# A change to a kernel

A Trainium2 kernel in Tile. Each change is traced through the code before it is run; then its result is given, and at the end why.

## The inputs

From the reference program:

~~~python
kernel_name = 'mk_pixart_seq_d1_seqx_r4_5fe24f'
~~~

The reference program's inputs, by name, type and shape:

~~~text
x: float32 [16, 256, 256]
cond_1024: float32 [16, 256]
ctx_1024: float32 [16, 256, 256]
L0_xcond_W_mod: float32 [256, 1536]
L0_xcond_b_mod: float32 [1536]
L0_xcond_W_qkv: float32 [256, 768]
L0_xcond_b_qkv: float32 [768]
L0_xcond_W_proj: float32 [256, 256]
L0_xcond_b_proj: float32 [256]
L0_xcond_W_qc: float32 [256, 256]
L0_xcond_b_qc: float32 [256]
L0_xcond_W_kvc: float32 [256, 512]
L0_xcond_b_kvc: float32 [512]
L0_xcond_W_cproj: float32 [256, 256]
L0_xcond_b_cproj: float32 [256]
L0_xcond_W_mlp1: float32 [256, 1024]
L0_xcond_b_mlp1: float32 [1024]
L0_xcond_W_mlp2: float32 [1024, 256]
L0_xcond_b_mlp2: float32 [256]
~~~

## The kernel

This version passes the check below.

~~~python
from collections import defaultdict
from contextlib import ExitStack
import concourse.bass as bass
import concourse.tile as tile
from concourse import mybir
from concourse.masks import make_identity
from concourse._compat import with_exitstack
F32 = mybir.dt.float32
F32R = mybir.dt.float32r
AF = mybir.ActivationFunctionType
ALU = mybir.AluOpType
AX = mybir.AxisListType
P = 128
EPS = 1e-6
@with_exitstack
def pixart_block(
    ctx: ExitStack,
    tc: tile.TileContext,
    x, cond, ctxt,
    W_mod, b_mod, W_qkv, W_proj, b_proj, W_qc, W_kvc,
    W_cproj, b_cproj, W_mlp1, W_mlp2, b_mlp2, bias_rows,
    out,
):
    nc = tc.nc
    B, N, H = x.shape
    NH = 16
    HD = H // NH
    SCALE = HD ** -0.5
    NT = N // P
    KC = H // P
    MLP = W_mlp1.shape[1]
    NF = MLP // P
    class InOrder:
        def __init__(self, eng, on):
            self.eng, self.on = eng, on
        def __getattr__(self, op):
            f = getattr(self.eng, op)
            def issue(*a, **k):
                i = f(*a, **k)
                return tc.keep_in_program_order(i) if self.on else i
            return issue
    E_ = {'L0': -16, 'L1': 1, 'S0': -7, 'A0': 0, 'T0': 1, 'H': (7, 11, 14, 15), 'S1': 5, 'A1': 7, 'L2': 9, 'T1': 9, 'S2': 32, 'AP': 23, 'DV': (0, 1), 'HP': (0, 0), 'BZ': {}, 'AV': {1: [(1, 3)], 5: [(0, 0)], 9: [(0, 1)], 13: [(0, 2)]}, 'W1P': [(-4, 4), (-4, 14), (-3, 7), (-3, 8), (-3, 12), (-3, 13), (-3, 15), (-2, 1), (-2, 11)], 'W2P': [(-2, 3), (-2, 5), (-2, 11), (-2, 13), (-1, 1), (-1, 3), (0, 0)], 'XP': 1, 'IL': 1, 'MF': 0, 'SH': 4, 'RAMP': 1, 'HA': 3, 'MP': 16, 'W': (7, 1, 0, 0), 'PRE': 'z0q first L0a L0b L0d z1kp z0k ld2 L1a first first T0t ld3 L1b z1qp first T0h T0l first one0 K0a z2kp z2qp rest K0b K0x0 L1d K0y0p L2a L2b first K0l K0l0 Q0a Q0b T1a Q0l Q0x0 Q0l0 Q0y0p Q0y1p T1b K0l1 Q0l1 K0y1p V0a K0x1p V0b K1a K1b K1p Q0x1 Q1a L2d s0.0 T2a s0.1 K1s Q1b T2p s0.4 s0.9 V1a s0.5 Q1p s0.3 V1b s0.6 K2a s0.7 s0.8 first s0.2 Q1s Q2a s0.12 m0.0 s0.13 one2 K2b s0.14 one1 Q2b s0.15 s0.11 rest s1.1', 'SL0': {0: 'Q2p s0.10', 1: 'V2a s1.0 K2p s1.4', 3: 's1.2 m0.1 s1.5', 5: 's1.7 s1.3', 7: 'rest', 8: 's1.6 s1.8 Q2s', 10: 'rest K2s s1.9 V2b', 11: 's1.10 s1.12', 12: 'm1.0 s1.11', 13: 's1.14', 15: 's1.15 s1.13'}, 'SL1': {0: 'rest', 3: 'rest', 8: 'rest', 12: 'rest'}}
    PE = InOrder(nc.tensor, True)
    ACT, DVE, POOL, SP = (InOrder(e, True) for e in (nc.scalar, nc.vector, nc.gpsimd, nc.sync))
    const = ctx.enter_context(tc.tile_pool(name="const", bufs=1))
    work = ctx.enter_context(tc.tile_pool(name="work", bufs=2))
    dram = ctx.enter_context(tc.tile_pool(name="dram", bufs=2, space=bass.MemoryType.DRAM))
    psum = ctx.enter_context(tc.tile_pool(name="psum", bufs=2, space=bass.MemoryType.PSUM))
    def ps_gen(name):
        return psum.tile([P, 512], F32, tag="gen", name=name, bufs=3)
    wz = const.tile([P, P], F32, name="wz")
    DVE.memset(wz, 0.0)
    ident = const.tile([P, P], F32, name="ident")
    make_identity(nc, ident)
    mhalf = const.tile([P, 2], F32, name="mhalf")
    POOL.memset(mhalf, -0.5)
    big = [const.tile([P, 2, 8, N], F32R, name=f"big{i}") for i in range(3)]
    vts = [const.tile([P, NT, NH, 32], F32, name=f"v{i}") for i in range(3)]
    wself = const.tile([P, 16, H], F32R, name="wself")
    ones = const.tile([8, N], F32, name="ones")
    DVE.memset(ones, 1.0)
    BMOD, BQKV, BQC, BKVC, BM1 = 0, 12, 18, 20, 24
    ct_ = work.tile([B, 2, H], F32, tag="qkh", name="c_sb", bufs=3)
    c_sb, th = ct_[:, 0], ct_[:, 1]
    SP.dma_start(c_sb, cond)
    X = {}
    def tok(ap, b):
        return ap[b].rearrange("(t p) h -> p t h", p=P)
    def load_x(b):
        X[b] = work.tile([P, NT, H], F32, tag="x", name=f"x_{b}", bufs=4)
        SP.dma_start(X[b], tok(x, b))
    load_x(0)
    brow = const.tile([32, P], F32, name="brow")
    SP.dma_start(brow, bias_rows)
    def stage(w_ap, c0, name, tag="pt", bufs=10):
        t = work.tile([P, KC, H], F32, tag=tag, name=name, bufs=bufs)
        SP.dma_start(t, w_ap[:, c0:c0 + H].rearrange("(k p) c -> p k c", p=P))
        return t
    def split(hi, lo, src, eng=POOL, hp=0):
        (DVE, POOL, ACT)[E_['HP'][hp]].tensor_copy(hi, src) if E_['HP'][hp] < 2 else ACT.copy(hi, src)
        eng.tensor_tensor(lo, src, hi, ALU.subtract)
    def wtile(name, c):
        return [const.tile([P, KC, c], F32R, name=f"{name}{s}") for s in ("h", "l")]
    Wq, Wk, Wv, Wp = [[wself[:, 4 * i:4 * i + 2], wself[:, 4 * i + 2:4 * i + 4]] for i in range(4)]
    Wqc = wtile("wqc", H)
    Wkc, Wvc, Wcp = wtile("wkc", H), wtile("wvc", H), wtile("wcp", H)
    cpT = const.tile([P, 12, B], F32, name="cpT")
    bqkv = const.tile([P, 6, B], F32, name="bqkv")
    sc1 = const.tile([P, 2, 2, B], F32, name="sc1")
    bT = const.tile([P, 32], F32, name="bT")
    sT = const.tile([P, KC, B], F32, name="sT")
    cb = const.tile([P, H], F32, name="cb")
    gd = dram.tile([B, 4, H], F32, name="gd", bufs=1)
    cd = dram.tile([1, H], F32, name="cd", bufs=1)
    def cols(dst, src, rhs, bias, name):
        pst = ps_gen(f"ps_{name}")
        n = 0
        for w in src:
            for t in range(w.shape[2] // P):
                for k in range(KC):
                    PE.matmul(pst[:, n * B:(n + 1) * B], w[:, k, t * P:(t + 1) * P], rhs[:, k],
                              start=(k == 0), stop=(k == KC - 1))
                n += 1
        DVE.tensor_tensor(dst, pst[:, :n * B].rearrange("p (n b) -> p n b", b=B),
                          bias.unsqueeze(2).to_broadcast([P, n, B]), ALU.add)
    def cols_wide(dst, w, lhs, bias, name):
        row = work.tile([B, H], F32, tag="xg", name=f"row_{name}")
        pst = ps_gen(f"ps_{name}")
        for k in range(KC):
            PE.matmul(pst[:B, :H], lhs[:, k], w[:, k], start=(k == 0), stop=(k == KC - 1))
        ACT.copy(row, pst[:B, :H])
        yield
        pst = ps_gen(f"psc_{name}")
        for n in range(KC):
            PE.transpose(pst[:, n * B:(n + 1) * B], row[:, n * P:(n + 1) * P], ident[:B, :B])
        DVE.tensor_tensor(dst, pst[:, :KC * B].rearrange("p (n b) -> p n b", b=B),
                          bias.unsqueeze(2).to_broadcast([P, KC, B]), ALU.add)
    def busy(n):
        if n == 0:
            return
        pst = psum.tile([P, 2, N], F32, tag="o", name="ps_warm", bufs=1)
        for _ in range(n):
            PE.matmul(pst[:, 0, :P], wz, wz, start=True, stop=True)
    def setup_first():
        wm = {c: stage(W_mod, c * H, f"wmod{c}") for c in (1, 0)}
        wk, wq = stage(W_qkv, H, "wk_f"), stage(W_qkv, 0, "wq_f")
        load_x(1)
        wv = stage(W_qkv, 2 * H, "wv_f")
        dummy = const.tile([P, 2], F32, name="dummy")
        ACT.activation(dummy, mhalf, AF.Tanh)
        ACT.activation(th, c_sb, AF.Tanh, scale=0.5)
        DVE.scalar_tensor_tensor(th, th, 1.0, c_sb, ALU.add, ALU.mult)
        DVE.tensor_scalar(th, th, 0.5, None, ALU.mult)
        for v in vts:
            POOL.memset(v[:, :, :, HD:], 1.0)
        yield
        busy(E_['W'][0])
        pst = ps_gen("ps_silu")
        for k in range(KC):
            PE.transpose(pst[:, k * B:(k + 1) * B], th[:, k * P:(k + 1) * P], ident[:B, :B])
        ACT.copy(sT.rearrange("p k b -> p (k b)"), pst[:, :KC * B])
        pst = ps_gen("ps_brow")
        PE.transpose(pst[:, :32], brow, ident[:32, :32])
        ACT.copy(bT, pst[:, :32])
        busy(E_['W'][1])
        ACT.copy(Wk[0], wk)
        POOL.tensor_tensor(Wk[1], wk, Wk[0], ALU.subtract)
        scale = cols_wide(cpT[:, 2:4], wm[1], sT, bT[:, BMOD + 2:BMOD + 4], "scale")
        shift = cols_wide(cpT[:, 0:2], wm[0], sT, bT[:, BMOD:BMOD + 2], "shift")
        next(scale)
        ACT.copy(Wq[0], wq)
        POOL.tensor_tensor(Wq[1], wq, Wq[0], ALU.subtract)
        next(shift)
        busy(E_['W'][2])
        yield
        next(scale, None)
        DVE.tensor_scalar(sc1[:, 0], cpT[:, 2:4], 1.0, None, ALU.add)
        yield
        next(shift, None)
        busy(E_['W'][3])
        yield
        cols(bqkv[:, 2:4], [wk], cpT, bT[:, BQKV + 2:BQKV + 4], "bk")
        yield
        cols(bqkv[:, 0:2], [wq], cpT, bT[:, BQKV:BQKV + 2], "bq")
        ACT.copy(Wv[0], wv)
        DVE.tensor_tensor(Wv[1], wv, Wv[0], ALU.subtract)
        yield
        cols(bqkv[:, 4:6], [wv], cpT, bT[:, BQKV + 4:BQKV + 6], "bv")
    def setup_rest():
        gA, bb = [work.tile([B, 2, H], F32, tag="pt", name=n, bufs=10) for n in ("gA", "bb")]
        bc = const.tile([1, H], F32, name="bc")
        wg, wp = stage(W_mod, 2 * H, "wga", "g", 4), stage(W_proj, 0, "wp_f", "g", 4)
        wkc, wqc = stage(W_kvc, 0, "wkc_f", "g", 4), stage(W_qc, 0, "wqc_f", "g", 4)
        wvc, wcp = stage(W_kvc, H, "wvc_f", "x1", 4), stage(W_cproj, 0, "wcp_f", "x1", 4)
        SP.dma_start(bb[:, 0], b_mod[2 * H:3 * H].partition_broadcast(B))
        SP.dma_start(bb[:, 1], b_proj.partition_broadcast(B))
        SP.dma_start(bc, b_cproj.partition_broadcast(1))
        yield
        pst = ps_gen("ps_ga")
        for k in range(KC):
            PE.matmul(pst[:B, :H], sT[:, k], wg[:, k], start=(k == 0), stop=(k == KC - 1))
        DVE.tensor_tensor(gA[:, 0], pst[:B, :H], bb[:, 0], ALU.add)
        yield
        pst = ps_gen("ps_pb")
        for k in range(KC):
            PE.matmul(pst[:B, :H], bqkv[:, 4 + k], wp[:, k], start=(k == 0), stop=(k == KC - 1))
        DVE.tensor_tensor(gA[:, 1], pst[:B, :H], bb[:, 1], ALU.add)
        DVE.tensor_tensor(gA[:, 1], gA[:, 1], gA[:, 0], ALU.mult)
        SP.dma_start(gd[:, 0:2], gA)
        yield
        split(Wp[0], Wp[1], wp)
        yield
        split(Wkc[0], Wkc[1], wkc)
        yield
        split(Wqc[0], Wqc[1], wqc)
        yield
        split(Wvc[0], Wvc[1], wvc)
        yield
        pst = ps_gen("ps_cb")
        for k in range(KC):
            PE.matmul(pst[:1, :H], bT[:, BKVC + 2 + k:BKVC + 3 + k], wcp[:, k],
                      start=(k == 0), stop=(k == KC - 1))
        DVE.tensor_tensor(bc, pst[:1, :H], bc, ALU.add)
        SP.dma_start(cd, bc)
        SP.dma_start(cb, cd[0].partition_broadcast(P))
        split(Wcp[0], Wcp[1], wcp)
    class Box:
        pass
    def layernorm(src, name):
        o = Box()
        def stats():
            o.st = work.tile([P, NT, 6], F32, tag="bnst", name=f"st_{name}")
            for t in range(NT):
                DVE.bn_stats(o.st[:, t], src()[:, t])
        def rstd():
            o.mv = work.tile([P, NT, 2], F32, tag="bnmv", name=f"mv_{name}")
            for t in range(NT):
                DVE.bn_aggr(o.mv[:, t], o.st[:, t])
            o.rs = work.tile([P, NT], F32, tag="rstd", name=f"rs_{name}")
            DVE.tensor_scalar(o.rs, o.mv[:, :, 1], EPS, None, ALU.add)
            POOL.tensor_tensor(o.rs, o.rs, mhalf, ALU.pow)
        def apply(eng="act"):
            o.xn = work.tile([P, NT, H], F32, tag="xn", name=f"xn_{name}")
            if eng == "act":
                nb = work.tile([P, NT], F32, tag="nb", name=f"nb_{name}")
                DVE.scalar_tensor_tensor(nb, o.mv[:, :, 0], -1.0, o.rs, ALU.mult, ALU.mult)
            for t in range(NT):
                if eng == "act":
                    ACT.activation(o.xn[:, t], src()[:, t], AF.Identity, bias=nb[:, t:t + 1],
                                   scale=o.rs[:, t:t + 1])
                else:
                    DVE.tensor_scalar(o.xn[:, t], src()[:, t], o.mv[:, t, 0:1], o.rs[:, t:t + 1],
                                      ALU.subtract, ALU.mult)
        o.steps = [stats, rstd, apply]
        return o
    def transposed(src, name, scale=None):
        o = Box()
        def turn():
            o.ps = ps_gen(f"psT_{name}")
            for f in range(KC):
                for t in range(NT):
                    PE.transpose(o.ps[:, f * N + t * P:f * N + (t + 1) * P],
                                 src()[:, t, f * P:(f + 1) * P], ident)
        def high():
            hi = work.tile([P, KC, N], F32R, tag="xTh", name=f"xTh_{name}")
            lo = work.tile([P, KC, N], F32R, tag="xTl", name=f"xTl_{name}")
            o.xT = (hi, lo)
            if scale is None:
                ACT.copy(hi.rearrange("p k n -> p (k n)"), o.ps)
            else:
                for f in range(KC):
                    ACT.activation(hi[:, f], o.ps[:, f * N:(f + 1) * N], AF.Identity, scale=scale[f])
        def low():
            hi, lo = o.xT
            if scale is None:
                DVE.tensor_tensor(lo.rearrange("p k n -> p (k n)"), o.ps,
                                  hi.rearrange("p k n -> p (k n)"), ALU.subtract)
            else:
                for f in range(KC):
                    DVE.scalar_tensor_tensor(lo[:, f], o.ps[:, f * N:(f + 1) * N], scale[f],
                                             hi[:, f], ALU.mult, ALU.subtract)
        def low_pool():
            hi, lo = o.xT
            y = work.tile([P, KC, N], F32, tag="A", name=f"y_{name}")
            for f in range(KC):
                ACT.activation(y[:, f], o.ps[:, f * N:(f + 1) * N], AF.Identity, scale=scale[f])
            POOL.tensor_tensor(lo, y, hi, ALU.subtract)
        o.parts = [turn, high, low]
        o.low_pool = low_pool
        o.steps = [lambda: (turn(), high()), low]
        return o
    def mm3(dst, W, f, xT):
        n = 0
        for k in range(KC):
            for a, b in ((W[0], xT[0]), (W[0], xT[1]), (W[1], xT[0])):
                PE.matmul(dst, a[:, k, f * P:(f + 1) * P], b[:, k],
                          start=(n == 0), stop=(n == 3 * KC - 1))
                n += 1
    def mm3_tok(dst, xT, t, W, kn=KC, start=True, stop=True):
        n = 0
        for k in range(kn):
            for a, b in ((xT[0], W[0]), (xT[0], W[1]), (xT[1], W[0])):
                PE.matmul(dst, a[:, k, t * P:(t + 1) * P], b[:, k],
                          start=(start and n == 0), stop=(stop and n == 3 * kn - 1))
                n += 1
    def to_stack(W, src, bias, dst, which, name):
        o = Box()
        lo_row = (2, 1)[which]
        def first():
            o.ps = ps_gen(f"ps_{name}")
            mm3(o.ps[:, 0:N], W, 0, src.xT)
        def second():
            mm3(o.ps[:, N:], W, 1, src.xT)
            o.hi = work.tile([P, KC, N], F32R, tag="qkh", name=f"h_{name}", bufs=3)
            for f in range(KC):
                ACT.activation(o.hi[:, f], o.ps[:, f * N:(f + 1) * N], AF.Identity, bias=bias[f])
        def low():
            o.lo = work.tile([P, KC, N], F32R, tag="qkl", name=f"l_{name}", bufs=3)
            for f in range(KC):
                DVE.scalar_tensor_tensor(o.lo[:, f], o.ps[:, f * N:(f + 1) * N], bias[f], o.hi[:, f],
                                         ALU.add, ALU.subtract)
        def low_pool():
            o.lo = work.tile([P, KC, N], F32R, tag="qkl", name=f"l_{name}", bufs=3)
            y = work.tile([P, KC, N], F32, tag="A", name=f"y_{name}")
            for f in range(KC):
                ACT.activation(y[:, f], o.ps[:, f * N:(f + 1) * N], AF.Identity, bias=bias[f])
            POOL.tensor_tensor(o.lo, y, o.hi, ALU.subtract)
        def send(f, part, q=SP):
            row = f * 64 + ((0, 3 - lo_row)[part] if part < 2 else lo_row)
            q.dma_start(dst[row:row + 4 * HD - 3:4].bitcast(F32), (o.hi if part < 2 else o.lo)[:, f].bitcast(F32))
        def send_all():
            for part in range(3):
                for f in range(KC):
                    send(f, part)
        o.send = send
        o.parts = [first, second, low]
        o.low_pool = low_pool
        o.steps = [first, second, lambda: (low(), send_all())]
        return o
    def to_v(W, src, vt, name):
        o = Box()
        def first():
            o.ps = ps_gen(f"psv_{name}")
            mm3_tok(o.ps[:, 0:H], src.xT, 0, W)
        def second():
            mm3_tok(o.ps[:, H:], src.xT, 1, W)
            ACT.copy(vt[:, :, :, 0:HD], o.ps.rearrange("p (t h i) -> p t h i", t=NT, h=NH))
        o.steps = [first, second]
        return o
    X1 = {}
    G = {}
    X2d = dram.tile([B, N, H], F32, name="x2d", bufs=1)
    def load(u):
        if u.kind == "s":
            load_x(u.b)
        else:
            u.ct = work.tile([P, NT, H], F32, tag="c", name=f"c_{u.b}")
            SP.dma_start(u.ct, tok(ctxt, u.b))
    def bc_t(ap):
        return ap.unsqueeze(1).to_broadcast([P, NT, H])
    def build_pre(u):
        b = u.b
        u.mx = None
        if u.kind == "s":
            ln = layernorm(lambda: X[b], f"s{b}")
            u.ln = [ln]
            T = transposed(lambda: ln.xn, f"s{b}", [sc1[:, 0, f, b:b + 1] for f in range(KC)])
            u.T = [T]
            u.K = to_stack(Wk, T, [bqkv[:, 2 + f, b:b + 1] for f in range(KC)], u.k, 1, f"k{b}")
            u.Q = to_stack(Wq, T, [bqkv[:, f, b:b + 1] for f in range(KC)], u.q, 0, f"q{b}")
            u.V = to_v(Wv, T, u.v, f"s{b}")
        else:
            lc = layernorm(lambda: u.ct, f"c{b}")
            lx = layernorm(lambda: X1[b], f"q{b}")
            def plus_cb():
                POOL.tensor_tensor(X1[b], X1[b], bc_t(cb), ALU.add)
            apply = lx.steps[2]
            lx.steps[2] = lambda: (apply(), plus_cb())
            u.ln = [lc, lx]
            Tc = transposed(lambda: lc.xn, f"c{b}")
            Tx = transposed(lambda: lx.xn, f"q{b}")
            u.T = [Tc, Tx]
            u.K = to_stack(Wkc, Tc, [bT[:, BKVC + f:BKVC + f + 1] for f in range(KC)], u.k, 1, f"kc{b}")
            u.Q = to_stack(Wqc, Tx, [bT[:, BQC + f:BQC + f + 1] for f in range(KC)], u.q, 0, f"qc{b}")
            u.V = to_v(Wvc, Tc, u.v, f"c{b}")
    def build_post(u):
        b, name = u.b, f"{u.kind}{u.b}"
        W = Wp if u.kind == "s" else Wcp
        o = Box()
        def begin():
            if u.kind == "c":
                return
            G[b] = work.tile([P, 2, H], F32, tag="g", name=f"g_{b}", bufs=4)
            SP.dma_start(G[b].rearrange("p a h -> p (a h)"),
                         gd[b, 0:2].rearrange("a h -> (a h)").partition_broadcast(P))
            o.xg = work.tile([P, NT, H], F32, tag="xg", name=f"xg_{b}")
            POOL.tensor_tensor(o.xg, X[b], bc_t(G[b][:, 1]), ALU.add)
        def turn(t):
            if t == 0:
                o.A = work.tile([P, NT, H], F32, tag="A", name=f"A_{name}")
            o.ps = ps_gen(f"psA{t}_{name}")
            for g in range(4):
                PE.transpose(o.ps[:, g * P:(g + 1) * P],
                             u.oT[g // 2][:, g % 2, t * P:(t + 1) * P], ident)
        def norm(t):
            pv = o.ps.rearrange("p (a r c) -> p a r c", a=8, r=2)
            rc = work.tile([P, 8, 2, 1], F32, tag="rc", name=f"rc{t}_{name}")
            DVE.reciprocal(rc, pv[:, :, :, HD:HD + 1])
            DVE.tensor_tensor(o.A[:, t].rearrange("p (r a i) -> p a r i", r=2, a=8),
                              pv[:, :, :, 0:HD], rc.to_broadcast([P, 8, 2, HD]), ALU.mult)
        aT = transposed(lambda: o.A, f"a{name}")
        def proj(t):
            if t == 0:
                o.pp = ps_gen(f"psP_{name}")
            mm3_tok(o.pp[:, t * H:(t + 1) * H], aT.xT, t, W)
        def end():
            pv = o.pp.rearrange("p (t h) -> p t h", t=NT)
            t1 = work.tile([P, NT, H], F32, tag="t1", name=f"t1_{name}")
            if u.kind == "s":
                DVE.tensor_tensor(t1, pv, bc_t(G[b][:, 0]), ALU.mult)
                X1[b] = work.tile([P, NT, H], F32, tag="x1", name=f"x1_{b}", bufs=4)
                POOL.tensor_tensor(X1[b], o.xg, t1, ALU.add)
            else:
                DVE.tensor_tensor(t1, pv, X1[b], ALU.add)
                SP.dma_start(tok(X2d, b), t1)
        u.post = [begin, lambda: turn(0), lambda: norm(0), lambda: turn(1), lambda: norm(1),
                  *aT.steps, lambda: proj(0), lambda: proj(1), end]
    def heads(g):
        return [(par, 2 * g + j) for j in range(2) for par in range(2)]
    def s_tile(u, g, par, t):
        pst = psum.tile([P, 512], F32, tag="s", name=f"s_{u.n}_{g}{par}{t}")
        for j in range(2):
            PE.matmul(pst[:, j * N:(j + 1) * N],
                      u.q[par * 64:par * 64 + 63, 2 * g + j, t * P:(t + 1) * P],
                      u.k[par * 64:par * 64 + 63, 2 * g + j, :], start=True, stop=True)
            if j == 0:
                yield
        if u.mx is None:
            u.mx = work.tile([P, 2, 2, 4, NT], F32, tag="mx", name=f"mx_{u.n}", bufs=3)
        outer = (g // 2, par) if u.halves else (par, g // 2)
        DVE.tensor_reduce(u.mx[:, outer[0], outer[1], 2 * (g % 2):2 * (g % 2) + 2, t],
                          pst.rearrange("p (j n) -> p j n", j=2), AX.X, ALU.max)
        yield
    def m_part(u, hf=None):
        mx = u.mx if hf is None else u.mx[:, hf]
        n, pairs = (32, slice(0, 8)) if hf is None else (16, slice(4 * hf, 4 * hf + 4))
        pst = ps_gen(f"psm_{u.n}_{hf}")
        PE.transpose(pst[:n, :P], mx.rearrange("p r f a t -> p (r f a t)" if hf is None else
                                               "p r a t -> p (r a t)"), ident)
        m = work.tile([n, P], F32R, tag="m", name=f"m_{u.n}_{hf}")
        ACT.mul(m, pst[:n, :P], -1.0)
        for par in range(2):
            SP.dma_start(u.q[par * 64 + 63:par * 64 + 64, pairs, :].bitcast(F32),
                         m[par * n // 2:(par + 1) * n // 2].bitcast(F32))
    def t_part(u, g, h):
        par, pair = heads(g)[h]
        pst = psum.tile([P, 512], F32, tag="st", name=f"st_{u.n}_{g}_{h}")
        for c in range(NT):
            PE.matmul(pst[:, c * N:(c + 1) * N],
                      u.k[par * 64:par * 64 + 64, pair, c * P:(c + 1) * P],
                      u.q[par * 64:par * 64 + 64, pair, :], start=True, stop=True)
            if c == 0:
                yield
        pt = work.tile([P, NT, N], F32, tag="pt", name=f"pt_{u.n}_{g}_{h}", bufs=10)
        ACT.activation(pt.rearrange("p c n -> p (c n)"), pst, AF.Exp, scale=SCALE)
        u.pt[g, h] = pt
        yield
    def in_turn(*pieces):
        for _ in range(2):
            for f in pieces:
                next(f)
    def av_part(u, g):
        if g % 2 == 0:
            u.po = psum.tile([P, 2, N], F32, tag="o", name=f"o_{u.n}_{g}", bufs=1)
        for c in range(NT):
            for h, (par, pair) in enumerate(heads(g)):
                PE.matmul(u.po[h * 32:(h + 1) * 32, g % 2], u.v[:, c, par * 8 + pair], u.pt[g, h][:, c],
                          start=(c == 0), stop=(c == NT - 1), tile_position=(0, h * 32))
        if g % 2 == 1:
            oT = work.tile([P, 2, N], F32, tag="oT", name=f"oT_{u.n}_{g}", bufs=4)
            last = u.n == nu - 1 and g == 3
            (DVE.tensor_copy if last else ACT.copy)(oT.rearrange("p g n -> p (g n)"),
                                                    u.po.rearrange("p g n -> p (g n)"))
            u.oT.append(oT)
    seq = [("s", b) for b in range(3)]
    for b in range(B):
        if b + 3 < B:
            seq.append(("s", b + 3))
        seq.append(("c", b))
    units = []
    for n, (kind, b) in enumerate(seq):
        u = Box()
        u.n, u.kind, u.b = n, kind, b
        u.qk, u.v = big[n % 3], vts[n % 3]
        u.q, u.k = u.qk[:, 0], u.qk[:, 1]
        u.oT, u.pt = [], {}
        u.ahead = 0 if n == len(seq) - 1 else min(E_['SH'], E_['RAMP'] * max(n - 1, 0))
        u.halves = u.ahead < E_['HA']
        units.append(u)
    nu = len(units)
    M = {}
    def mlp_load(b):
        m = M[b] = Box()
        m.h, m.hT = {}, {}
        m.xt = work.tile([P, NT, H], F32, tag="x", name=f"x2_{b}", bufs=4)
        SP.dma_start(m.xt, tok(X2d, b))
        m.ln = layernorm(lambda: m.xt, f"m{b}")
    def mlp_stats(b):
        M[b].ln.steps[0]()
        M[b].ln.steps[1]()
    def mlp_apply(b):
        M[b].ln.steps[2]("dve")
    def mlp_residual(b):
        m = M[b]
        m.g = work.tile([P, 2, H], F32, tag="g", name=f"gm_{b}", bufs=4)
        SP.dma_start(m.g.rearrange("p a h -> p (a h)"),
                     gd[b, 2:4].rearrange("a h -> (a h)").partition_broadcast(P))
        m.xg = work.tile([P, NT, H], F32, tag="xg", name=f"xmg_{b}")
        DVE.tensor_tensor(m.xg, m.xt, bc_t(m.g[:, 1]), ALU.add)
    def mlp_T(b):
        m = M[b]
        pst = ps_gen(f"psT_m{b}")
        for f in range(KC):
            for t in range(NT):
                PE.transpose(pst[:, f * N + t * P:f * N + (t + 1) * P],
                             m.ln.xn[:, t, f * P:(f + 1) * P], ident)
        y = work.tile([P, KC, N], F32, tag="A", name=f"xTf_m{b}")
        hi, lo = (Wkc, Wqc)[b % 2]
        for f in range(KC):
            DVE.tensor_scalar(y[:, f], pst[:, f * N:(f + 1) * N], sc1[:, 1, f, b:b + 1],
                              cpT[:, 6 + f, b:b + 1], ALU.mult, ALU.add)
        if b in E_['DV']:
            DVE.tensor_copy(hi, y)
        else:
            for f in range(KC):
                ACT.activation(hi[:, f], pst[:, f * N:(f + 1) * N], AF.Identity,
                               bias=cpT[:, 6 + f, b:b + 1], scale=sc1[:, 1, f, b:b + 1])
        DVE.tensor_tensor(lo, y, hi, ALU.subtract)
        m.xT = (hi, lo)
    NCH = NF // 2
    def mlp_first(b, c, park=None):
        tag = "st" if park is None else "s"
        ph = psum.tile([P, 2, N], F32, tag=tag, name=f"ph_{b}_{c}")
        for j in range(2):
            mm3(ph[:, j], W1, 2 * c + j, M[b].xT)
        if park is not None:
            kept = work.tile([P, 2, N], F32, tag=park[0], name=f"hk_{b}_{c}", bufs=park[1])
            for j in range(2):
                f = BM1 + 2 * c + j
                DVE.tensor_scalar(kept[:, j], ph[:, j], bT[:, f:f + 1], None, ALU.add)
            ph = kept
        M[b].h[c] = ph
    def mlp_gelu(b, c):
        ph = M[b].h.pop(c)
        hf = work.tile([P, 2, N], F32, tag="pt", name=f"hf_{b}_{c}", bufs=10)
        hh = work.tile([P, 2, N], F32R, tag="qkh", name=f"hh_{b}_{c}", bufs=3)
        hl = work.tile([P, 2, N], F32R, tag="qkl", name=f"hl_{b}_{c}", bufs=3)
        for dst in (hf, hh):
            if b == 0:
                ACT.activation(dst, ph, AF.Gelu_apprx_tanh)
                continue
            for j in range(2):
                f = BM1 + 2 * c + j
                ACT.activation(dst[:, j], ph[:, j], AF.Gelu_apprx_tanh, bias=bT[:, f:f + 1])
        POOL.tensor_tensor(hl, hf, hh, ALU.subtract)
        M[b].hT[c] = (hh, hl)
    def mlp_second(b, c):
        m = M[b]
        hT = m.hT.pop(c)
        if c == 0:
            m.po = [psum.tile([P, H], F32, tag=("s", "gen")[b % 2], name=f"po{t}_{b}", bufs=(2, 3)[b % 2])
                    for t in range(NT)]
        for t in range(NT):
            mm3_tok(m.po[t], hT, t, [W2[0][:, 2 * c:2 * c + 2], W2[1][:, 2 * c:2 * c + 2]],
                    kn=2, start=(c == 0), stop=(c == NCH - 1))
        if c == NCH - 1:
            t1 = work.tile([P, NT, H], F32, tag="t1", name=f"mt_{b}")
            for t in range(NT):
                DVE.tensor_tensor(t1[:, t], m.po[t], m.g[:, 0], ALU.mult)
            y = work.tile([P, NT, H], F32, tag="x1", name=f"y_{b}", bufs=4)
            DVE.tensor_tensor(y, m.xg, t1, ALU.add)
            SP.dma_start(tok(out, b), y)
    T_ = {'SELF': {'L': (0, 2, 4), 'T': (11, 12), 'K': (15, 18, 21), 'Q': (19, 20, 22), 'V': (23, 23)}, 'CROSS': {'L0': (1, 1, 6), 'L1': (2, 7, 12), 'T0': (11, 12), 'T1': (15, 17), 'K': (18, 18, 22), 'Q': (19, 20, 21), 'V': (22, 24)}, 'LAST': {'L0': (1, 1, 6), 'L1': (17, 17, 19), 'T0': (11, 12), 'T1': (21, 22), 'K': (15, 18, 19), 'Q': (24, 24, 25), 'V': (22, 27)}, 'POST': (3, 4, 4, 7, 7, 11, 12, 14, 14, 15), 'POSTC': (1, 3, 4, 7, 7, 11, 11, 13, 15, 15), 'FIRST': {'L0': (2, 3, 6), 'L1': (17, 18, 19), 'T0': (13, 14), 'T1': (21, 22), 'K': (17, 19, 20), 'Q': (23, 24, 25), 'V': (27, 28)}}
    W1P, W2P = E_['W1P'], E_['W2P']
    W1 = [wself[:, 8 * i:8 * i + 8].rearrange("p (k c) h -> p k (c h)", k=KC) for i in range(2)]
    W2 = [big[2][:, 0], big[2][:, 1]]
    def mlp_w1():
        wf = [stage(W_mlp1, j * H, f"w1_{j}", "x", 4) for j in range(4)]
        wm = [stage(W_mod, c * H, f"wmod{c}", "g", 4) for c in (3, 4)]
        for j, t in enumerate(wf):
            yield
            c = slice(j * H, (j + 1) * H)
            split(W1[0][:, :, c], W1[1][:, :, c], t, hp=1)
        yield
        for k in (0, 2):
            yield from cols_wide(cpT[:, 6 + k:8 + k], wm[k // 2], sT, bT[:, BMOD + 6 + k:BMOD + 8 + k], f"cpm{k}")
        DVE.tensor_scalar(sc1[:, 1], cpT[:, 8:10], 1.0, None, ALU.add)
    def mlp_w2():
        wf = []
        for j in range(4):
            wf.append(work.tile([P, 2, H], F32, tag="x", name=f"w2_{j}", bufs=4))
            SP.dma_start(wf[j], W_mlp2[j * H:(j + 1) * H].rearrange("(k p) c -> p k c", p=P))
        wgm = stage(W_mod, 5 * H, "wgm", "g", 4)
        gB, bb = [work.tile([B, 2, H], F32, tag="c", name=n) for n in ("gB", "bb2")]
        SP.dma_start(bb[:, 0], b_mod[5 * H:6 * H].partition_broadcast(B))
        SP.dma_start(bb[:, 1], b_mlp2.partition_broadcast(B))
        for j, t in enumerate(wf):
            yield
            split(W2[0][:, 2 * j:2 * j + 2], W2[1][:, 2 * j:2 * j + 2], t, hp=1)
        yield
        pst = ps_gen("ps_gm")
        for k in range(KC):
            PE.matmul(pst[:B, :H], sT[:, k], wgm[:, k], start=(k == 0), stop=(k == KC - 1))
        DVE.tensor_tensor(gB[:, 0], pst[:B, :H], bb[:, 0], ALU.add)
        DVE.tensor_tensor(gB[:, 1], bb[:, 1], gB[:, 0], ALU.mult)
        SP.dma_start(gd[:, 2:4], gB)
    for u in units:
        build_pre(u)
        build_post(u)
    at = defaultdict(list)
    def place(n, steps, periods):
        for f, p in zip(steps, periods, strict=True):
            at[n + p // 16, p % 16].append(f)
    tiles, maxima = defaultdict(list), defaultdict(list)
    for u in units[1:]:
        def score(d, g, *a):
            d[g // 16, g % 16].append((u, *a))
        g = 16 * (u.n - 1) - u.ahead
        if u.halves:
            score(maxima, g + 17, 1)
        if u.n == 1:
            continue
        for i in range(16):
            par = (i + u.ahead) % 2 if E_['XP'] else i // 2 % 2
            score(tiles, g + i, i // 4, par, i // 2 % 2 if E_['XP'] else i % 2)
        if u.halves:
            score(maxima, g + 9, 0)
        else:
            score(maxima, g + E_['MP'])
    for n, u in enumerate(units):
        if n > 2:
            t = T_["SELF" if u.kind == "s" else "FIRST" if u.b == 0 else "LAST" if u.b == B - 1 else "CROSS"]
            if u.kind == "s":
                place(n - 3, u.ln[0].steps, t["L"])
                place(n - 3, u.T[0].steps, t["T"])
            else:
                for i in range(2):
                    place(n - 3, u.ln[i].steps, t[f"L{i}"])
                    place(n - 3, u.T[i].steps, t[f"T{i}"])
            for k in "KQV":
                place(n - 3, getattr(u, k).steps, t[k])
        place(n + 1, u.post, T_["POST" if u.kind == "s" else "POSTC"])
    w1, w2, first, rest = mlp_w1(), mlp_w2(), setup_first(), setup_rest()
    def run(*steps):
        for f in steps:
            f()
    u0, u1 = units[:2]
    def one_rows(i):
        for par in range(2):
            SP.dma_start(big[i][par * 64 + 63:par * 64 + 64, 1].bitcast(F32), ones)
    u2 = units[2]
    word = {}
    for n, v in (("0", u0), ("1", u1), ("2", u2)):
        for c in "KQV":
            o = getattr(v, c)
            for k, f in zip("abc", o.steps):
                word[c + n + k] = f
        for k, f in zip("abc", v.ln[0].steps):
            word["L" + n + k] = f
        word["L" + n + "d"] = lambda v=v: v.ln[0].steps[2]("dve")
        for k, f in zip("ab", v.T[0].steps):
            word["T" + n + k] = f
    for n, v in (("0", u0), ("1", u1), ("2", u2)):
        word["T" + n + "t"], word["T" + n + "h"], word["T" + n + "l"] = v.T[0].parts
        word["T" + n + "p"] = v.T[0].low_pool
        for c in "KQ":
            o = getattr(v, c)
            word[c + n + "l"] = o.parts[2]
            word[c + n + "p"] = o.low_pool
            for f in range(KC):
                for q, k in enumerate("xyl"):
                    word[f"{c}{n}{k}{f}"] = lambda o=o, q=q, f=f: o.send(f, q)
                    word[f"{c}{n}{k}{f}p"] = lambda o=o, q=q, f=f: o.send(f, q, POOL)
            word[c + n + "s"] = lambda o=o: [o.send(f, q) for f in range(KC) for q in range(3)]
    for n in range(2):
        for i in range(16):
            word[f"s{n}.{i}"] = lambda n=n, i=i: in_turn(s_tile(units[n], i // 4, i // 2 % 2, i % 2))
        for h in range(2):
            word[f"m{n}.{h}"] = lambda n=n, h=h: m_part(units[n], h)
    for n in range(3):
        word[f"one{n}"] = lambda n=n: one_rows(n)
    for n in range(3):
        for h, c in enumerate("qk"):
            for e, q in (("", DVE), ("p", POOL)):
                word[f"z{n}{c}{e}"] = lambda n=n, h=h, q=q: q.memset(big[n][:, h].bitcast(F32), 0.0)
    for n in range(9):
        word[f"b{n}"] = lambda n=n: busy(n)
    word["ld2"], word["ld3"] = lambda: load(units[2]), lambda: load(units[3])
    word["rest"] = lambda: next(rest, None)
    word["first"] = lambda: next(first, None)
    for w in E_['PRE'].split():
        word[w]()
    for p, ws in E_['SL0'].items():
        at[0, p] = [word[w] for w in ws.split()] + at[0, p]
    for p, ws in E_['SL1'].items():
        at[1, p] = [word[w] for w in ws.split()] + at[1, p]
    ACT.on = POOL.on = SP.on = False
    at_end = defaultdict(list)
    def end(p, f, *a):
        at_end[p // 16 - 1, p % 16].append(lambda: f(*a))
    for b in range(2):
        end(E_[f"L{b}"], mlp_load, b)
        end(E_[f"S{b}"], mlp_stats, b)
        end(E_[f"A{b}"], mlp_apply, b)
        end(E_[f"T{b}"], mlp_T, b)
    for c, p in enumerate(E_['H']):
        end(p, mlp_first, 0, c, (("c", 2), ("x1", 4))[c // 2])
    end(E_['L2'], mlp_load, 2)
    for n, u in enumerate(units):
        nxt = units[n + 1] if n + 1 < nu else None
        ACT.on = n >= nu - 1
        for p in range(16):
            if E_['MF']:
                for a in maxima[n, p]:
                    m_part(*a)
            pieces = [t_part(u, p // 4, p % 4 ^ E_['XP'])] + [s_tile(*a) for a in tiles[n, p]]
            if E_['IL']:
                in_turn(*pieces[:2])
            else:
                for q in pieces[:2]: in_turn(q)
            for q in pieces[2:]: in_turn(q)
            if not E_['MF']:
                for a in maxima[n, p]:
                    m_part(*a)
            for back, g in E_['AV'].get(p, ()):
                if n >= back:
                    av_part(units[n - back], g)
            for f in at[n, p]:
                f()
            if (n - nu, p) in W1P:
                next(w1, None)
            if (n - nu, p) in W2P:
                next(w2, None)
            for f in at_end[n - nu, p]:
                f()
            if p == 5 and n + 4 < nu:
                load(units[n + 4])
    for p in range(16):
        for back, g in E_['AV'].get(p, ()):
            if back:
                av_part(units[-1], g)
    pst = iter(units[-1].post)
    chunks = [(b, c) for b in range(B) for c in range(NCH)]
    mlp_first(*chunks[4])
    mlp_gelu(*chunks[0])
    next(pst)()
    mlp_first(*chunks[5])
    next(pst)()
    next(pst)()
    for i, (b, c) in enumerate(chunks):
        ACT.on = i < E_['AP']
        if i + 1 < len(chunks):
            mlp_gelu(*chunks[i + 1])
        if c == 0 and 0 < b < B - 1:
            mlp_T(b + 1)
        if i > 3 and i + 2 < len(chunks):
            mlp_first(*chunks[i + 2])
        if i > 0:
            mlp_second(*chunks[i - 1])
        for _, f in zip(range(2), pst):
            f()
        if c == 1 and b + 2 < B:
            mlp_stats(b + 2)
            mlp_apply(b + 2)
        if c == 2:
            mlp_residual(b)
        if c == 3 and b + 3 < B:
            mlp_load(b + 3)
    mlp_second(*chunks[-1])
_P = 'L0_xcond_'
_INS = ['x', 'cond_1024', 'ctx_1024'] + [_P + n for n in (
    'W_mod', 'b_mod', 'W_qkv', 'W_proj', 'b_proj', 'W_qc', 'W_kvc',
    'W_cproj', 'b_cproj', 'W_mlp1', 'W_mlp2', 'b_mlp2')] + ['bias_rows']
_OUTS = [((16, 256, 256), 'float32')]
def _layout(inputs):
    import numpy as _np
    def heads_inner(a):
        s = a.shape
        return a.reshape(s[:-1] + (s[-1] // 128, 8, 16)).swapaxes(-1, -2).reshape(s)
    a = {n: _np.asarray(v) for n, v in inputs.items()}
    for n, c in (("qkv", 512), ("qc", 256), ("kvc", 256)):
        for k in ("W_", "b_"):
            k = _P + k + n
            a[k] = _np.concatenate([heads_inner(a[k][..., :c]), a[k][..., c:]], axis=-1)
    a["bias_rows"] = _np.concatenate(
        [a[_P + n].reshape(-1, 128) for n in ("b_mod", "b_qkv", "b_qc", "b_kvc", "b_mlp1")])
    return {n: _np.ascontiguousarray(v) for n, v in ((n, a[n]) for n in _INS)}
def kernel(**inputs):
    import numpy as _np
    import concourse.bacc as _bacc
    import concourse.tile as _tile
    from concourse import mybir as _mybir
    from concourse.bass_utils import run_bass_kernel_spmd as _run
    nc = _bacc.Bacc("TRN2", target_bir_lowering=False, num_devices=1)
    arrays, args = {}, []
    for name, a in _layout(inputs).items():
        arrays[f"in_{name}_dram"] = a
        args.append(nc.dram_tensor(f"in_{name}_dram", a.shape, _mybir.dt.from_np(a.dtype), kind="ExternalInput").ap())
    for i, (shape, dtype) in enumerate(_OUTS):
        dt = _mybir.dt.from_np(_np.dtype(dtype))
        args.append(nc.dram_tensor(f"out_{i}_dram", shape, dt, kind="ExternalOutput").ap())
    with _tile.TileContext(nc, schedule_with_timeline_sim=True) as tc:
        pixart_block(tc, *args)
    r = _run(nc, [arrays], core_ids=[0])
    return r.results[0]["out_0_dram"]
~~~

## The check

Each version is built for the chip and then run in the instruction-level simulator with its race detector on. The run must end, and the outputs must be finite and agree with the reference within bounds. A version can fail by a data race, a semaphore race, a deadlock, NaN or inf, wrong values, a read of memory that it has not written, or a refusal by the build. The simulator fills memory that was never written with NaN and refuses most reads of bytes that still belong to an earlier tile. Tile gives a tile its slot at its first write; tiles of one tag take their slots in the order in which the code first writes them, while other ready work may be reordered; a deadlock over slots is found when the kernel is built.

## Change 1, to the kernel above

~~~diff
--- before.py
+++ after.py
@@ -39,7 +39,7 @@
                 i = f(*a, **k)
                 return tc.keep_in_program_order(i) if self.on else i
             return issue
-    E_ = {'L0': -16, 'L1': 1, 'S0': -7, 'A0': 0, 'T0': 1, 'H': (7, 11, 14, 15), 'S1': 5, 'A1': 7, 'L2': 9, 'T1': 9, 'S2': 32, 'AP': 23, 'DV': (0, 1), 'HP': (0, 0), 'BZ': {}, 'AV': {1: [(1, 3)], 5: [(0, 0)], 9: [(0, 1)], 13: [(0, 2)]}, 'W1P': [(-4, 4), (-4, 14), (-3, 7), (-3, 8), (-3, 12), (-3, 13), (-3, 15), (-2, 1), (-2, 11)], 'W2P': [(-2, 3), (-2, 5), (-2, 11), (-2, 13), (-1, 1), (-1, 3), (0, 0)], 'XP': 1, 'IL': 1, 'MF': 0, 'SH': 4, 'RAMP': 1, 'HA': 3, 'MP': 16, 'W': (7, 1, 0, 0), 'PRE': 'z0q first L0a L0b L0d z1kp z0k ld2 L1a first first T0t ld3 L1b z1qp first T0h T0l first one0 K0a z2kp z2qp rest K0b K0x0 L1d K0y0p L2a L2b first K0l K0l0 Q0a Q0b T1a Q0l Q0x0 Q0l0 Q0y0p Q0y1p T1b K0l1 Q0l1 K0y1p V0a K0x1p V0b K1a K1b K1p Q0x1 Q1a L2d s0.0 T2a s0.1 K1s Q1b T2p s0.4 s0.9 V1a s0.5 Q1p s0.3 V1b s0.6 K2a s0.7 s0.8 first s0.2 Q1s Q2a s0.12 m0.0 s0.13 one2 K2b s0.14 one1 Q2b s0.15 s0.11 rest s1.1', 'SL0': {0: 'Q2p s0.10', 1: 'V2a s1.0 K2p s1.4', 3: 's1.2 m0.1 s1.5', 5: 's1.7 s1.3', 7: 'rest', 8: 's1.6 s1.8 Q2s', 10: 'rest K2s s1.9 V2b', 11: 's1.10 s1.12', 12: 'm1.0 s1.11', 13: 's1.14', 15: 's1.15 s1.13'}, 'SL1': {0: 'rest', 3: 'rest', 8: 'rest', 12: 'rest'}}
+    E_ = {'L0': -16, 'L1': 1, 'S0': -7, 'A0': 0, 'T0': 1, 'H': (7, 11, 14, 15), 'S1': 5, 'A1': 7, 'L2': 9, 'T1': 9, 'S2': 32, 'AP': 23, 'DV': (0, 1), 'HP': (0, 0), 'BZ': {}, 'AV': {1: [(1, 2), (1, 3)], 9: [(0, 0), (0, 1)]}, 'AHEAD': (0, 0, 0, 0, 0, 2), 'W1P': [(-4, 4), (-4, 14), (-3, 7), (-3, 8), (-3, 12), (-3, 13), (-3, 15), (-2, 1), (-2, 11)], 'W2P': [(-2, 3), (-2, 5), (-2, 11), (-2, 13), (-1, 1), (-1, 3), (0, 0)], 'XP': 1, 'IL': 1, 'MF': 0, 'SH': 4, 'RAMP': 1, 'HA': 3, 'MP': 16, 'W': (7, 1, 0, 0), 'PRE': 'z0q first L0a L0b L0d z1kp z0k ld2 L1a first first T0t ld3 L1b z1qp first T0h T0l first one0 K0a z2kp z2qp rest K0b K0x0 L1d K0y0p L2a L2b first K0l K0l0 Q0a Q0b T1a Q0l Q0x0 Q0l0 Q0y0p Q0y1p T1b K0l1 Q0l1 K0y1p V0a K0x1p V0b K1a K1b K1p Q0x1 Q1a L2d s0.0 T2a s0.1 K1s Q1b T2p s0.4 s0.9 V1a s0.5 Q1p s0.3 V1b s0.6 K2a s0.7 s0.8 first s0.2 Q1s Q2a s0.12 m0.0 s0.13 one2 K2b s0.14 one1 Q2b s0.15 s0.11 rest s1.1', 'SL0': {0: 'Q2p s0.10', 1: 'V2a s1.0 K2p s1.4', 3: 's1.2 m0.1 s1.5', 5: 's1.7 s1.3', 7: 'rest', 8: 's1.6 s1.8 Q2s', 10: 'rest K2s s1.9 V2b', 11: 's1.10 s1.12', 12: 'm1.0 s1.11', 13: 's1.14', 15: 's1.15 s1.13'}, 'SL1': {0: 'rest', 3: 'rest', 8: 'rest', 12: 'rest'}}
     PE = InOrder(nc.tensor, True)
     ACT, DVE, POOL, SP = (InOrder(e, True) for e in (nc.scalar, nc.vector, nc.gpsimd, nc.sync))
     const = ctx.enter_context(tc.tile_pool(name="const", bufs=1))
@@ -72,7 +72,7 @@
     load_x(0)
     brow = const.tile([32, P], F32, name="brow")
     SP.dma_start(brow, bias_rows)
-    def stage(w_ap, c0, name, tag="pt", bufs=10):
+    def stage(w_ap, c0, name, tag="pt", bufs=14):
         t = work.tile([P, KC, H], F32, tag=tag, name=name, bufs=bufs)
         SP.dma_start(t, w_ap[:, c0:c0 + H].rearrange("(k p) c -> p k c", p=P))
         return t
@@ -167,7 +167,7 @@
         yield
         cols(bqkv[:, 4:6], [wv], cpT, bT[:, BQKV + 4:BQKV + 6], "bv")
     def setup_rest():
-        gA, bb = [work.tile([B, 2, H], F32, tag="pt", name=n, bufs=10) for n in ("gA", "bb")]
+        gA, bb = [work.tile([B, 2, H], F32, tag="pt", name=n, bufs=14) for n in ("gA", "bb")]
         bc = const.tile([1, H], F32, name="bc")
         wg, wp = stage(W_mod, 2 * H, "wga", "g", 4), stage(W_proj, 0, "wp_f", "g", 4)
         wkc, wqc = stage(W_kvc, 0, "wkc_f", "g", 4), stage(W_qc, 0, "wqc_f", "g", 4)
@@ -441,7 +441,7 @@
                       u.q[par * 64:par * 64 + 64, pair, :], start=True, stop=True)
             if c == 0:
                 yield
-        pt = work.tile([P, NT, N], F32, tag="pt", name=f"pt_{u.n}_{g}_{h}", bufs=10)
+        pt = work.tile([P, NT, N], F32, tag="pt", name=f"pt_{u.n}_{g}_{h}", bufs=14)
         ACT.activation(pt.rearrange("p c n -> p (c n)"), pst, AF.Exp, scale=SCALE)
         u.pt[g, h] = pt
         yield
@@ -474,7 +474,7 @@
         u.qk, u.v = big[n % 3], vts[n % 3]
         u.q, u.k = u.qk[:, 0], u.qk[:, 1]
         u.oT, u.pt = [], {}
-        u.ahead = 0 if n == len(seq) - 1 else min(E_['SH'], E_['RAMP'] * max(n - 1, 0))
+        u.ahead = 0 if n == len(seq) - 1 else (*E_['AHEAD'], *[E_['SH']] * n)[n]
         u.halves = u.ahead < E_['HA']
         units.append(u)
     nu = len(units)
@@ -532,7 +532,7 @@
         M[b].h[c] = ph
     def mlp_gelu(b, c):
         ph = M[b].h.pop(c)
-        hf = work.tile([P, 2, N], F32, tag="pt", name=f"hf_{b}_{c}", bufs=10)
+        hf = work.tile([P, 2, N], F32, tag="pt", name=f"hf_{b}_{c}", bufs=14)
         hh = work.tile([P, 2, N], F32R, tag="qkh", name=f"hh_{b}_{c}", bufs=3)
         hl = work.tile([P, 2, N], F32R, tag="qkl", name=f"hl_{b}_{c}", bufs=3)
         for dst in (hf, hh):
@@ -560,7 +560,14 @@
             y = work.tile([P, NT, H], F32, tag="x1", name=f"y_{b}", bufs=4)
             DVE.tensor_tensor(y, m.xg, t1, ALU.add)
             SP.dma_start(tok(out, b), y)
-    T_ = {'SELF': {'L': (0, 2, 4), 'T': (11, 12), 'K': (15, 18, 21), 'Q': (19, 20, 22), 'V': (23, 23)}, 'CROSS': {'L0': (1, 1, 6), 'L1': (2, 7, 12), 'T0': (11, 12), 'T1': (15, 17), 'K': (18, 18, 22), 'Q': (19, 20, 21), 'V': (22, 24)}, 'LAST': {'L0': (1, 1, 6), 'L1': (17, 17, 19), 'T0': (11, 12), 'T1': (21, 22), 'K': (15, 18, 19), 'Q': (24, 24, 25), 'V': (22, 27)}, 'POST': (3, 4, 4, 7, 7, 11, 12, 14, 14, 15), 'POSTC': (1, 3, 4, 7, 7, 11, 11, 13, 15, 15), 'FIRST': {'L0': (2, 3, 6), 'L1': (17, 18, 19), 'T0': (13, 14), 'T1': (21, 22), 'K': (17, 19, 20), 'Q': (23, 24, 25), 'V': (27, 28)}}
+    T_ = {
+        "SELF": {"L": (0, 2, 6), "T": (10, 12), "K": (18, 18, 20), "Q": (20, 20, 22), "V": (22, 26)},
+        "CROSS": {"L0": (0, 2, 6), "L1": (4, 6, 8), "T0": (10, 12), "T1": (12, 14),
+                  "K": (18, 18, 20), "Q": (20, 20, 22), "V": (22, 26)},
+        "FIRST": {"L0": (0, 2, 6), "L1": (18, 18, 20), "T0": (10, 12), "T1": (22, 24),
+                  "K": (18, 18, 20), "Q": (26, 26, 28), "V": (22, 26)},
+        "POST": (0, 6, 8, 6, 8, 10, 12, 14, 14, 16),
+    }
     W1P, W2P = E_['W1P'], E_['W2P']
     W1 = [wself[:, 8 * i:8 * i + 8].rearrange("p (k c) h -> p k (c h)", k=KC) for i in range(2)]
     W2 = [big[2][:, 0], big[2][:, 1]]
@@ -619,7 +626,7 @@
             score(maxima, g + E_['MP'])
     for n, u in enumerate(units):
         if n > 2:
-            t = T_["SELF" if u.kind == "s" else "FIRST" if u.b == 0 else "LAST" if u.b == B - 1 else "CROSS"]
+            t = T_["SELF" if u.kind == "s" else "FIRST" if u.b in (0, B - 1) else "CROSS"]
             if u.kind == "s":
                 place(n - 3, u.ln[0].steps, t["L"])
                 place(n - 3, u.T[0].steps, t["T"])
@@ -629,7 +636,7 @@
                     place(n - 3, u.T[i].steps, t[f"T{i}"])
             for k in "KQV":
                 place(n - 3, getattr(u, k).steps, t[k])
-        place(n + 1, u.post, T_["POST" if u.kind == "s" else "POSTC"])
+        place(n + 1, u.post, T_["POST"])
     w1, w2, first, rest = mlp_w1(), mlp_w2(), setup_first(), setup_rest()
     def run(*steps):
         for f in steps:
@@ -699,31 +706,28 @@
     for n, u in enumerate(units):
         nxt = units[n + 1] if n + 1 < nu else None
         ACT.on = n >= nu - 1
-        for p in range(16):
-            if E_['MF']:
-                for a in maxima[n, p]:
+        for p in range(0, 16, 2):
+            even, odd = [[s_tile(*a) for a in tiles[n, q]] for q in (p, p + 1)]
+            in_turn(t_part(u, p // 4, p % 4 ^ 1), *even[:1])
+            in_turn(*odd[:1], t_part(u, p // 4, p % 4))
+            for f in even[1:] + odd[1:]:
+                in_turn(f)
+            for q in (p, p + 1):
+                for back, g in E_['AV'].get(q, ()):
+                    if n >= back:
+                        av_part(units[n - back], g)
+            for q in (p, p + 1):
+                for a in maxima[n, q]:
                     m_part(*a)
-            pieces = [t_part(u, p // 4, p % 4 ^ E_['XP'])] + [s_tile(*a) for a in tiles[n, p]]
-            if E_['IL']:
-                in_turn(*pieces[:2])
-            else:
-                for q in pieces[:2]: in_turn(q)
-            for q in pieces[2:]: in_turn(q)
-            if not E_['MF']:
-                for a in maxima[n, p]:
-                    m_part(*a)
-            for back, g in E_['AV'].get(p, ()):
-                if n >= back:
-                    av_part(units[n - back], g)
-            for f in at[n, p]:
-                f()
-            if (n - nu, p) in W1P:
-                next(w1, None)
-            if (n - nu, p) in W2P:
-                next(w2, None)
-            for f in at_end[n - nu, p]:
-                f()
-            if p == 5 and n + 4 < nu:
+                for f in at[n, q]:
+                    f()
+                if (n - nu, q) in W1P:
+                    next(w1, None)
+                if (n - nu, q) in W2P:
+                    next(w2, None)
+                for f in at_end[n - nu, q]:
+                    f()
+            if p == 4 and n + 4 < nu:
                 load(units[n + 4])
     for p in range(16):
         for back, g in E_['AV'].get(p, ()):
~~~

### Trace

1. Hunks, with B=16, N=H=256, NT=KC=2 and 32 units (s0–s3 = 0–3, c0 = 4, s15 = 27, c12–c15 = 28–31).
- `E_`: `AV` pairs groups at p=1 and p=9, and `AHEAD` is new. Touches PSUM tag "o", `oT`, `pt` lifetimes.
- `stage`, `setup_rest`, `t_part`, `mlp_gelu`: tag "pt" goes from 10 to 14 slots.
- `u.ahead`: 0,0,0,0,0,2, then 4, last 0. Touches `tiles`, `maxima`, `halves`.
- `T_`: new periods, LAST and POSTC removed, POST = (0,6,8,6,8,10,12,14,14,16). Touches tags "gen", "xTh", "xTl", "x1", and `X2d`.
- c15 uses FIRST, and all posts use POST.
- Main loop steps by 2 and regroups the calls. `load` moves to p=4.

2. Space, bytes per partition. const: `big` 49152, `vts` 12288, `wself` 16384, eight `wtile` 16384, small tiles about 6340, total about 100550. work: pt 14×2048 = 28672; x, g, x1, oT 32768; qkh, qkl 12288; xg, xn, xTh, xTl, A, c, t1 28672; small about 1860; total about 104260. The sum is about 200 KiB. The Trainium skill, "SBUF — State Buffer", gives about 208 KiB usable on trn2, so roughly 8 KiB remain. PSUM tags are unchanged at 3+2+2+1 banks.

3. Main loop. `p % 4 ^ 1` and `p % 4` give h=1,0 at p=0 and h=3,2 at p=2, so every head of every group is issued once. `av_part` for g=0,1 runs in trip p=8, after their `t_part`s at p=0..6. Groups 2,3 run in trip p=0 of the next unit, and for unit 31 in the tail loop `if back:`. At most 8+2 = 10 `pt` tiles are live, under 14. `u.oT[1]` exists at [n+1,1], ahead of `turn` at [n+1,6].

4. Scores. Are `u.q` and `u.k` sent before `s_tile` reads them?
- ahead 4: Q is sent at period 22 = [n−2,6], and tiles start at [n−2,12].
- Unit 5: tiles start at [3,14].
- FIRST: Q is sent at [2,12] and [29,12], and tiles start at [3,0] and [30,0].
- Unit 2: `K2s` is at [0,10], and tiles start at [1,0].
- Maxima, ahead 4: g+16 = [n−1,12], after the last tile at [n−1,11].
- Maxima, halves, unit 2: g+9 = [1,9] follows tile 7 at [1,7]. g+17 = [2,1] precedes group 2 at [2,8].

Reuse of `big[n % 3]` starts at [n−2,4], after unit n−3 ends at [n−3,15]. `vts` is rewritten at [n−2,10], after the last AV at [n−2,1].

5. `X1` lookups. `end` of unit n is at [n+2,0].
- c0 stats at [2,2] follow s0's `end` at [2,0].
- c1 at [3,4] follows [3,0].
- c14 at [27,4] follows s14 at [27,0].
- c15 at [29,2] follows s15 at [29,0].

No key is missing. Tag "x1": X1[0..3] are written at [2..5,0], c0 frees one at [6,0], and X1[4] arrives at [7,0]. Four slots suffice.

6. Tag "gen", 3 slots, PE in program order.
- p6 steady state: psQ, psA0 and psA1 fill the slots. Q `low` frees psQ before V `first`.
- p6 of a FIRST period: psA0, psA1, psT_q, then psv. Is that a fourth live tile? psA0 has no reader (step 8), so its last accessor is its own transposes and its slot returns.
- p10 of FIRST: psv, psT_a, ps_qc. `V second` frees psv for the next turn.
- p12: psT_a, psT, psm, and psm is freed by `ACT.mul`.

No cycle forms on this tag.

7. Tag "xTh", 2 slots. In a CROSS period at p12, `Tx` high needs a slot while aT and Tc are live. aT is freed by `proj(1)` at p14. `proj` needs aT low (DVE, p12) and a gen slot, and only psT of Tx is held. `ACT.on` is False in these periods, so the Exp calls may pass the waiting copy. Tx low on DVE comes after `proj` in `at[n,14]`. In FIRST at p10, aT high waits for `Q second` or `V second`, and neither depends on it. This delays work without blocking it.

8. POST order. The steps are begin, turn(0), norm(0), turn(1), norm(1), with periods 0,6,8,6,8. So `at[n+1,6]` = turn(0), turn(1) and `at[n+1,8]` = norm(0), norm(1). `turn` does `o.ps = ps_gen(f"psA{t}_{name}")`, one attribute, overwritten by turn(1). `norm(0)` takes `pv = o.ps.rearrange(...)` when it is called, which is now psA1. `o.A[:, 0]` therefore receives the attention output of tokens 128..255. This holds for units 0..30; unit 31 runs `iter(units[-1].post)` in list order. The values are finite and wrong, and nothing stops the run here.

9. POST period 16. `place` stores at `at[n + p // 16, p % 16]`. Unit 29 (c13): `place(30, ...)` puts `end` at [31,0], which runs. Unit 30 (c14): `place(31, ...)` puts `end` at [32,0]. The loop `for n, u in enumerate(units)` stops at n=31, and the tail replays only unit 31's post. In the passing code POSTC ended at 15, giving [31,15]. The only writer of `X2d` is `SP.dma_start(tok(X2d, b), t1)` in `end`, so `X2d[14]` is never written.

10. Who reads it? `if c == 3 and b + 3 < B: mlp_load(b + 3)` at b=11 issues `SP.dma_start(m.xt, tok(X2d, 14))`. `X2d[14]` is never written (step 9), so those bytes hold the NaN fill. The NaN then passes through:
- `bn_stats`, `pow` and `mlp_T(14)`;
- the residual `m.xg = m.xt + ...`;
- `y`, and from there all of `out[14]`.

No slot hangs on the missing `end`. psP of c14 and X1[14] lose a reader and are released earlier.

11. Remaining places.
- The first `W1` split at [28,14] overwrites `wself` row 12 (`Wp`). The `at[n, q]` calls, including s15's `proj`, come before `next(w1, None)`.
- `Wkc` and `Wqc` are last read at [29,2] and [29,10], before `mlp_T` at [31,1] and [31,9].
- `begin` at [1,0] reads `gd`, written by the third `rest` at [0,7].
- `load` at [1,4] takes the slot X[0] gave up at [1,0].
- `(0, 0)` in W2P never fires. The six earlier calls already finish `mlp_w2`.
- No operand, engine or manual semaphore is new.

12. The build should succeed: space fits and no slot cycle was found. Two faults are certain on every schedule. The `o.ps` overwrite gives finite wrong values early, but it shows only at the final comparison. The dropped `end` of c14 makes the load of `X2d[14]` carry NaN into batch 14, which is met during the run or at the finiteness test, ahead of the tolerance comparison. The forecast is failure by NaN. A report of that load as a read of unwritten memory is the next most likely form.

Verdict before the run: it produces NaN or inf (chance of passing: 1 in 100).

### Result

The version produced NaN or inf.

~~~text
NonfiniteError: x2d_106 has 65536 nan elements, 100%
~~~

## Trying a fix

Steps 9 and 10 found it: `x2d_106` is the DRAM tile `x2d`, and its 65536 NaN elements, 100%, match the 256 × 256 of unwritten `X2d[14]`. The final POST period must be 15. The order fault of step 8 also needs its pairs 6, 6 and 8, 8.

~~~diff
--- before.py
+++ after.py
@@ -567,5 +567,5 @@
         "FIRST": {"L0": (0, 2, 6), "L1": (18, 18, 20), "T0": (10, 12), "T1": (22, 24),
                   "K": (18, 18, 20), "Q": (26, 26, 28), "V": (22, 26)},
-        "POST": (0, 6, 8, 6, 8, 10, 12, 14, 14, 16),
+        "POST": (0, 6, 6, 8, 8, 10, 12, 14, 14, 15),
     }
     W1P, W2P = E_['W1P'], E_['W2P']
~~~

Period 15 puts the `end` of c14 at [31,15], inside the loop, and each `norm` now reads `o.ps` before the next `turn` replaces it. Keeping psA0 and psA1 both until period 8 would have blocked unit 5's `m_part` at [4,7]; here psA0 is released at 6. Space is unchanged and "gen" needs at most three live tiles. The remaining risk is a slot cycle on "xTh" or "gen" in the regrouped loop. Chance of passing: 85 in 100.

The patched version passed the check.

The passing run confirms that the two orders together work; neither was tested alone, nor on a chip. It cures both faults. "must be 15" and "also needs" are too strong: only unit 30's `end` was lost, and a tail that also ran [32,0] would save it. Any order with `norm(0)` before `turn(1)` would give each `norm` its own tile. A PSUM tile kept per `t` would do so too, but with both norms at period 8 it holds psA0 and psA1 beside psv. `m_part` at [4,7] then needs a fourth slot of "gen". That this would have blocked follows from the code and was not run. Given up are the paired turns ahead of both norms, and period 16 for units 0 to 29. No other place needs mending.

## Why change 1 failed

The rule comes from the code: the main loop runs a step filed by `place` only if `n + p // 16` is a period that it visits, 0 to 31. The tail runs the post steps of unit 31 from their list and those of no other unit. Before the change `POSTC` ended in 15, which kept unit 30's `end` inside the loop.

The second rule is that an attribute shared by two steps holds what was assigned last. The earlier tables ran `norm(0)` before `turn(1)`, which protected the single `o.ps`. The effect of this fault on values was not run alone.

A chip would be harmed too (not run): the MLP for batch 14 would start from whatever that DRAM held, and `out[14]` would be wrong.

The trace in hindsight. Step 9 decided it, and step 10 found the reader. The result settles the doubt of step 12: the unwritten DRAM was reported as NaN at `X2d` itself, so the path that step 10 follows onward to `out[14]` was not shown. Step 6 argued that the unread psA0 gives its slot back after its own transposes; the build of the failing version, which succeeded, shows that no slot cycle formed. The fault of step 8 was not run alone, and the patched version removes it.

To carry over. When a schedule table's period grows to 16 or more, compute the key for the last units and confirm that the loop or its tail visits it. When steps that share one attribute are reordered, check which value each reader picks up at the time it is called.
